# A change to a kernel

A Trainium2 kernel in raw Bass. Each change is traced through the code before it is run; then its result is given, and at the end why.

## The inputs

The reference program's inputs, by name, type and shape:

~~~text
x: float32 [384, 1024]
src: int32 [12288]
dst: int32 [12288]
edge_type_5: int32 [12288]
L0_gnn_edge_type_weights: float32 [4]
L0_gnn_wq: float32 [1024, 1024]
L0_gnn_bq: float32 [1024]
L0_gnn_wk: float32 [1024, 1024]
L0_gnn_bk: float32 [1024]
L0_gnn_wv: float32 [1024, 1024]
L0_gnn_bv: float32 [1024]
L0_gnn_wiq: float32 [1024, 1024]
L0_gnn_biq: float32 [1024]
L0_gnn_wik: float32 [1024, 1024]
L0_gnn_bik: float32 [1024]
L0_gnn_wiv: float32 [1024, 1024]
L0_gnn_biv: float32 [1024]
L0_gnn_wo: float32 [1024, 1024]
L0_gnn_bo: float32 [1024]
L0_mix_wq: float32 [1024, 1024]
L0_mix_wk: float32 [1024, 1024]
L0_mix_wv: float32 [1024, 1024]
L0_mix_wo: float32 [1024, 1024]
L0_mix_bo: float32 [1024]
L0_ffn_expert_sel: float32 [32, 1024]
L0_ffn_keys: float32 [32, 1024, 512]
L0_ffn_values: float32 [32, 512, 1024]
~~~

## The kernel

This version passes the check below. Parts that the changes do not touch are left out, as marked.

~~~python
from contextlib import ExitStack
import concourse.bass as bass
from concourse import mybir
F32 = mybir.dt.float32
FR = mybir.dt.float32r
F16 = mybir.dt.float16
BF = mybir.dt.bfloat16
I32 = mybir.dt.int32
U32 = mybir.dt.uint32
ACT = mybir.ActivationFunctionType
ALU = mybir.AluOpType
AX_X = mybir.AxisListType.X
P = 128
N = 384
NT = N // P
D = 1024
DC = D // P
H = 16
HD = D // H
E = 12288
EC = E // P
LAYERS = EC // 2
GROUPS = [0, 3, 1, 4, 2, 5]
GROUP = 16
FAR_EDGE = 1048576.0
NE = 32
ES = 512
EF = ES // P
TOPK = 4
HALF = 512
LANES = 64
SHARE = 32
WHOLE = NE // 2
FIXED = 8
LATE = NE - 4
SHARES_MAX = 44
TURNS_MAX = 1 + (SHARES_MAX + 3) // 4
SEATS = LATE + 4 * TURNS_MAX + 4
SLOTS = WHOLE + TURNS_MAX + 2
FAR = 4096.0
NOBODY = 2048.0
NEG = -1.0e30
EPS_LN = 1e-5
EPS_MIX = 1e-6
RAW = 4
SUB = 4
RING = 8
PTS = 4
PAIRS = H // 2
EARLY = 4
SPLIT_STEP = 8
STEPS = PAIRS * NT
XRING = 19
BLOCK = 4
LEAD = 3
BIAS_PIECES = 4
TABLE_AT = 6
GATE_PARTS = 3
MAGIC = 0x5F3759DF - 0x40000000 - 0x400000
PROJ = [("mq", "F"), ("mk", "T"), ("mv", "T"), ("v", "F"), ("mo", "T"), ("q", "F"), ("v2", "T"),
        ("k", "F"), ("q2", "F"), ("k2", "F"), ("o", "T")]
CHUNKS = 4 * len(PROJ)
SUBS = 2 * CHUNKS
COLS = ["bq", "bk", "bv", "biq", "bik"]
CONSTS_AT = [("ident", P), ("after", P), ("ones", P), ("pair", P), ("iota", N), ("layer", EC), ("own", 2 * NT), ("first", NE)]
N_CONST = 4
N_ROWS = 3
# ... lines 68 to 72 left out
    jobs, bank, signalled, sub, at = {}, 0, 0, 0, 0
# ... lines 74 to 93 left out
def gps_layer_kernel(nc, x, edges, etw, W, cols, rows, selT, keys, values, C, xt_dram, out):
# ... lines 95 to 97 left out
    with ctx:
        def sb(name, shape, dt):
            return ctx.enter_context(nc.sbuf_tensor(name, shape, dt))
        def sem(name):
            return ctx.enter_context(nc.semaphore(name))
        arena0 = (nc.sbuf_base + 31) // 32 * 32
        arena = sb("arena", [P, 3 * 6144 + 3 * 3072 + 32 + NT * N + D + 16 * D], F32)
        def at(name, shape, dt, off):
            return nc.alloc_sbuf_tensor_at(name, shape, dt, offset=arena0 + off)
        KB = 1024
        A0, A1, A2, F0, F1, F2 = 0, 24 * KB, 48 * KB, 72 * KB, 84 * KB, 96 * KB
        MASK = 108 * KB + 128
        BIV = MASK + NT * N * 4
        RAW_AT = BIV + 4 * KB
        WH_AT, WL_AT = RAW_AT + 32 * KB, RAW_AT + 48 * KB
# ... lines 113 to 144 left out
        at_place, before = list(range(XRING)), {}
# ... lines 146 to 149 left out
        late_table = F2 + 8 * KB
        xgT = [at(f"xgT{p}", [P, DC, P], F32, A2 + 16 * KB * (1 - p)) for p in range(2)]
        hT = [at(f"hT{p}", [P, EF, P], F32, (A2 + 20 * KB, late_table + 2 * KB)[p]) for p in range(2)]
        yh = at("yh", [P, 2, HALF], FR, A2 + 4 * KB)
        yl = at("yl", [P, 2, HALF], FR, A2 + 8 * KB)
        place = [at(f"place{p}", [P, N], FR, A2 + 12 * KB + 1536 * p) for p in range(2)]
        hsb = at("hsb", [P, ES], F32, A2 + 22 * KB)
        xt = at("xt", [P, NT, D], F32, F0)
        xtT = at("xtT", [P, DC, N], F32, A2 + 12 * KB)
        route = A2
        gates = at("gates", [P, NT, NE], F32, route)
# ... lines 161 to 174 left out
        tabf = at("tabf", [P, SLOTS], F32, late_table)
        tokf = at("tokf", [P, SLOTS], F32, late_table + 128)
        lane_less = at("lane_less", [P, LANES], F32, late_table + 3 * KB)
        rank01 = at("rank01", [P, NT, 2], F32, late_table + 3 * KB + 256)
        stack = at("stack", [P, NE], F32, late_table + 3 * KB + 384)
        parts = [at(f"parts{t}", [P, P], F32, late_table + 2 * KB + 512 * (t % 2)) for t in range(NT)]
        gate01 = at("gate01", [P, 1], F32, late_table + 3 * KB + 320)
        pair0 = at("pair0", [P, NT, P], F32, A2 + 20 * KB)
        m8 = at("m8", [P, NT, 8], F32, late_table + 256)
        pos = at("pos", [P, 4, NT * TOPK], F32, late_table + 384)
        gidx = at("gidx", [P, SLOTS], I32, late_table + 576)
        gate_rest = at("gate_rest", [P, 2, NT * TOPK], F32, late_table + 704)
        gate_bf = at("gate_bf", [P, NT * TOPK, GATE_PARTS], BF, late_table + 832)
# ... lines 188 to 202 left out
        plane = [nc.dram_tensor(f"plane{k}", (N * N, 1), F32).ap() for k in range(2)]
        key_dram = nc.dram_tensor("key_dram", (E, 1), F32).ap()
        plane_rows = [p.rearrange("(t p m) o -> p t (m o)", p=P, m=N) for p in plane]
        ident, after, ones = cst["ident"], cst["after"], cst["ones"]
# ... lines 207 to 225 left out
        banks = ctx.enter_context(nc.psum_tensor("ps", [P, 8, 512], F32))
        ps = [banks[:, b, :] for b in range(8)]
# ... lines 228 to 236 left out
        s_used = sem("s_used")
        s_bank = sem("s_bank")
        s_free = sem("s_free")
# ... lines 240 to 273 left out
        s_pto = sem("s_pto")
        s_pv = sem("s_pv")
        s_oh_hi = sem("s_oh_hi")
        s_o = sem("s_o")
        s_xt = sem("s_xt")
        s_xtt = sem("s_xtt")
        s_xtd = sem("s_xtd")
        s_r = sem("s_r")
        s_rv = sem("s_rv")
        s_xtc = sem("s_xtc")
        s_half = sem("s_half")
        s_zero = sem("s_zero")
        s_movable = sem("s_movable")
        s_gate = sem("s_gate")
# ... lines 288 to 290 left out
        s_pair0 = sem("s_pair0")
        s_rank01 = sem("s_rank01")
        s_stack = sem("s_stack")
        s_part = sem("s_part")
        s_parted = sem("s_parted")
        s_first = sem("s_first")
        s_gate0 = sem("s_gate0")
        s_in = sem("s_in")
        s_1s = sem("s_1s")
        s_ra = sem("s_ra")
        s_slots = sem("s_slots")
        s_seat = sem("s_seat")
        s_seats = sem("s_seats")
# ... lines 304 to 311 left out
        s_yh = sem("s_yh")
        s_yl = sem("s_yl")
# ... lines 314 to 320 left out
        def nth_split(s):
            return s + 1
        def unit_masked(u):
            return jobs["k21"]["first"] + u + 1 if u < EARLY else att_free + u + 1
        def normed_by_act(u):
            return u % (2 * NT) == 2 * NT - 1
        elu_banks = []
        def head_rows(side):
            return slice(HD * side, HD * side + HD)
        def exps(act, u):
            act.wait_ge(s_free, unit_masked(u))
            if u >= RING:
                act.wait_ge(s_t, u - RING + 1)
            nc.scalar.activation(pr[:, u % RING, :], sm[:, u % RING, :], ACT.Exp, scale=-1.0, bias=mx[:, 1, u:u + 1],
                                 accum_out=mx[:, 2, u:u + 1]).then_inc(s_e, 1)
        def attention_act(act, split_out):
            def normed(u):
                act.wait_ge(s_rv_a, u // 2 + 1)
                nc.scalar.activation(pr[:, u % RING, :], pr[:, u % RING, :], ACT.Copy, scale=mx[:, 3, u:u + 1]).then_inc(s_pa, 1)
            def turned_even(i):
                hp, n = i // NT, i % NT
                act.wait_ge(s_t, 2 * i + 1)
                if hp >= 2:
                    act.wait_ge(s_pv, hp - 1)
                nc.scalar.activation(pT[:, 2 * (hp % 2), :, n * P:(n + 1) * P],
                                     ps[4 + 2 * i % 3][:, 0:N].rearrange("p (c n) -> p c n", n=P), ACT.Copy).then_inc(s_pt, 1)
            def pair_hi(hp):
                act.wait_ge(s_pv, hp + 1)
                nc.scalar.activation(mbh[:, hp, :], ps[7][:, 0:N], ACT.Copy).then_inc(s_oh_hi, 1)
            for i in range(STEPS + 6):
                if 0 <= i - 3 < STEPS:
# ... lines 352 to 361 left out
        def edge_values(link):
            typ = ef[:, 2, :]
            link(nc.vector.tensor_scalar(code[:, :], typ, 0.0, w4[:, 4, 0:1], ALU.is_equal, ALU.mult))
            for k in range(1, 4):
                link(nc.vector.tensor_scalar(junk[:, 0:EC], typ, float(k), w4[:, 4, k:k + 1], ALU.is_equal, ALU.mult))
                link(nc.vector.tensor_tensor(code[:, :], code[:, :], junk[:, 0:EC], ALU.add))
        def masked(dve, u):
            dve.wait_ge(s_s, u + 1)
            if u >= RING:
                dve.wait_ge(s_e, u - RING + 1)
            nc.vector.tensor_tensor_reduce(out=sm[:, u % RING, :], in0=ps[u % 4][:, 0:N], in1=mask[:, u // 2 % NT, :], scale=-float(HD) ** -0.5,
                                           scalar=3.0e38, op0=ALU.add, op1=ALU.min, accum_out=mx[:, 1, u:u + 1])\
                .then_inc(s_free, 1)
        def inverse(dve, i):
            dve.wait_ge(s_e, 2 * i + 2)
            nc.vector.reciprocal(mx[:, 3, 2 * i:2 * i + 2], mx[:, 2, 2 * i:2 * i + 2]).then_inc(s_rv_a, 1)
        def attention_dve(dve, split_out):
            def turned_odd(i):
                hp, n = i // NT, i % NT
                dve.wait_ge(s_t, 2 * i + 2)
                if hp >= 2:
                    dve.wait_ge(s_pv, hp - 1)
                nc.vector.tensor_copy(pT[:, 2 * (hp % 2) + 1, :, n * P:(n + 1) * P],
                                      ps[4 + (2 * i + 1) % 3][:, 0:N].rearrange("p (c n) -> p c n", n=P)).then_inc(s_pto, 1)
            def pair_lo(hp):
                dve.wait_ge(s_oh_hi, hp + 1)
                nc.vector.tensor_tensor(mbl[:, hp, :], ps[7][:, 0:N], mbh[:, hp, :].bitcast(F32), ALU.subtract).then_inc(s_o, 1)
            for i in range(STEPS + 6):
                if EARLY // 2 <= i < STEPS:
# ... lines 391 to 401 left out
        def attention_pool(pool):
            for i in range(STEPS):
                pool.wait_ge(s_rv_a, i + 1)
                for u in (2 * i, 2 * i + 1):
                    if normed_by_act(u):
                        continue
                    nc.gpsimd.tensor_scalar(pr[:, u % RING, :], pr[:, u % RING, :], mx[:, 3, u:u + 1], None, ALU.mult).then_inc(s_p, 1)
# ... lines 409 to 422 left out
            def turn(u):
                if normed_by_act(u):
                    pe.wait_ge(s_pa, u // (2 * NT) + 1)
                else:
                    pe.wait_ge(s_p, u + 1 - u // (2 * NT))
                if u >= 3:
                    pe.wait_ge((s_pto, s_pt)[u % 2], (u - 1) // 2)
                for c in range(NT):
                    last = nc.tensor.transpose(ps[4 + u % 3][:, c * P:(c + 1) * P], pr[:, u % RING, c * P:(c + 1) * P], ident[:, :])
                last.then_inc(s_t, 1)
            def values_of(hp):
                pe.wait_ge(s_pt, NT * hp + NT)
                pe.wait_ge(s_pto, NT * hp + NT)
                if hp >= 1:
                    pe.wait_ge(s_o, hp)
                for c in range(NT):
                    for side in range(2):
                        h = 2 * hp + side
                        last = nc.tensor.matmul(ps[7][head_rows(side), 0:N], v2[:, c, h * HD:(h + 1) * HD], pT[:, h % PTS, c, :],
                                                start=(c == 0), stop=(c == NT - 1))
                last.then_inc(s_pv, 1)
# ... lines 444 to 463 left out
        def bank_filled(eng, j, b):
            if b == j["banks"] - 1 and j["sub_end"] > j["sub"]:
                eng.wait_ge(s_used, j["sub_end"])
            else:
                eng.wait_ge(s_bank, j["signals"] + b + 1)
        def split_early(name):
            k = order.index(name)
            return k + 1 == len(order) or jobs[order[k + 1]]["kind"] is not None
        def load_done(c):
            return 16 * (c // RAW + 1)
        def ring_landed(c, j):
            return 16 * (loads_before[c] + 1) + 16 * j
        def spent(c):
            return before[c] // 2 + 1
        def keys_at(s):
            return 8 * s - 4 if s >= 2 else 8 * s
        def values_at(s):
            return 8 * s + 8 if s == 1 or 2 <= s < WHOLE - 1 else 4 if s == 0 else 8 * WHOLE - 4
        put_banks, end_banks = (6, 7, 4, 5, 6, 7), (6, 7, 0, 1, 6, 7)
        share_keys, share_values = [8 * WHOLE - 20 + n for n in (0, 1, 8, 9)], [8 * WHOLE - 8 + n for n in (0, 1, 4, 5)]
        turn_banks, part_banks, logit_banks = [(3, 7), (0, 1), (2, 3)], (4, 7, 4), (5, 5, 7)
        o1_done = jobs["o1"]["first"] + att_units + 1
        @block.sync
        def _(sp):
            for t in range(NT):
                sp.dma_start(acc[:, t, :], x[t * P:(t + 1) * P, :]).then_inc(s_x[t], 16)
            sp.dma_start(ei[:, :, :], edges).then_inc(s_edges, 16)
# ... lines 491 to 499 left out
            def expert_chunks(src_ap, first_seat, c):
                e = [sp.value_load(slotx[0:1, q:q + 1], min_val=0, max_val=NE - 1) for q in (first_seat, first_seat + 1)]
                for half in range(2):
                    for side in range(2):
                        n = c + 2 * half + side
                        sp.wait_ge(s_spent, spent(n))
                        sp.dma_start(ring[at_place[n]], src_ap[bass.ds(e[side], 1), half].rearrange("a p k n -> p (a k) n"))\
                            .then_inc(s_ring[at_place[n]], 16)
            ahead = [src_ap[2 * s + side, half] for src_ap, s in ((keys, 0), (values, 0), (keys, 1), (keys, 2), (values, 1), (keys, 3))
                     for half in range(2) for side in range(2)]
            for c, chunk in enumerate(ahead):
# ... lines 511 to 513 left out
                    sp.wait_ge(s_t, 2 * STEPS)
                elif c == 7:
                    sp.wait_ge(s_pv, PAIRS)
                elif c in (11, 12):
                    sp.wait_ge(s_lo, nth_split(2 * (CHUNKS - RAW + c - 9) + 1))
                elif c == 17:
                    sp.wait_ge(s_first, 2)
                    sp.wait_ge(s_xtd, 16 * NT)
                elif c == 13:
                    sp.wait_ge(s_used, SUBS - 2)
                elif c == 15:
                    sp.wait_ge(s_used, SUBS)
                elif c >= XRING:
                    sp.wait_ge(s_spent, spent(c))
# ... lines 528 to 563 left out
        def _(pool):
# ... lines 565 to 570 left out
            def rows_of_keys(k):
                g = GROUP * GROUPS[k]
                pool.dma_start(key_rows[k % 3][:, :], key_dram[g * P:(g + GROUP) * P, :].rearrange("e o -> o e").to_broadcast([P, GROUP * P]))\
                    .then_inc(s_rowk[k % 3], 16)
# ... lines 575 to 623 left out
            def pool_wait(s, value):
                pool.wait_ge(s, value)
                pool.sem_inc(s_seen, 1)
            def gather(s, p, count):
                nc.gpsimd.tensor_copy(gcol[p][:, :], gidx[:, bass.ds(s, 1)]).then_inc(s_pch, 1)
                pool_wait(s_pch, count)
                nc.gpsimd.indirect_dma_start(xg, None, xt_dram, bass.IndirectOffsetOnAxis(gcol[p][:, :].bitcast(U32), 0),
                                             bounds_check=N - 1, oob_is_err=False).then_inc(s_g[p], 16)
            def row_out(t):
                pool.wait_ge(s_xt, (1, 2, 4)[t])
                pool.dma_start(xt_dram[t * P:(t + 1) * P, :], xt[:, t, :]).then_inc(s_xtd, 16)
            for t in range(2):
                row_out(t)
            pool.wait_ge(s_used, SUBS)
            nc.gpsimd.memset(small[:, 2, :], 0.0).then_inc(s_zero, 1)
            nc.gpsimd.tensor_scalar(small[:, 0, :], cst["iota"][:, 0:NE], FIXED - 0.5, None, ALU.is_ge).then_inc(s_movable, 1)
            nc.gpsimd.memset(xg, 0.0).then_inc(s_pch, 1)
            row_out(2)
            pool.wait_ge(s_pch, 1)
            pool.wait_ge(s_xtd, 16 * NT)
            pool.wait_ge(s_tab, 1)
            nc.gpsimd.indirect_dma_start(xg, None, xt_dram, bass.IndirectOffsetOnAxis(gidx[:, 1:2].bitcast(U32), 0),
                                         bounds_check=N - 1, oob_is_err=False).then_inc(s_g[1], 16)
            with pool.Fori(0, WHOLE // 2 - 1) as j:
                for p in range(2):
                    pool_wait(s_xT, 2 * j + p + 1)
# ... lines 650 to 660 left out
        def _(act):
            act.dma_start(call[:, 0:P], C["all"][:, 0:P]).then_inc(s_ident, 16)
            act.wait_ge(s_edges, 16)
            nc.scalar.activation(ef[:, 0:3, :], ei[:, :, :], ACT.Copy).then_inc(s_ef, 1)
            act.wait_ge(s_x[NT - 1], 16)
            act.dma_start(w4[:, 0, :], etw.to_broadcast([P, 4])).then_inc(s_const, 16)
# ... lines 667 to 671 left out
            def link(ins):
                chain[0] += 1
                ins.then_inc(s_ach, 1)
                act.wait_ge(s_ach, chain[0])
            def split(upto):
                for s in range(done[0], min(upto, SUBS)):
                    c = s // 2
                    act.wait_ge(s_load[c % RAW], load_done(c))
                    if s >= SUB:
                        act.wait_ge(s_used, s - SUB + 1)
                    nc.scalar.activation(wh[:, s % SUB], raw[:, c % RAW, 2 * (s % 2):2 * (s % 2) + 2, :], ACT.Copy)\
                        .then_inc(s_hi, 1)
                done[0] = max(done[0], min(upto, SUBS))
            def bank_of(j, b):
                return ps[4 * j["set"] + b]
# ... lines 687 to 690 left out
            act.wait_ge(s_keyt, 1)
            nc.scalar.activation(key_t[0:EC, :], ps[0][0:EC, 0:P], ACT.Copy).then_inc(s_keyc, 1)
            split(1)
            act.wait_ge(s_shift, 1)
            nc.scalar.activation(xn[:, NT - 1, 0:HALF], acc[:, NT - 1, 0:HALF], ACT.Identity, scale=mv2[:, NT - 1, 2:3],
                                 bias=mv2[:, NT - 1, 3:4]).then_inc(s_xn_a, 1)
            for name in order:
# ... lines 698 to 701 left out
                if name == "mq1":
                    act.wait_ge(s_spl, 1)
                    link(nc.scalar.activation(w4[:, 2, :], w4[:, 1, :], ACT.Exp, scale=-1.0))
                    nc.scalar.activation(w4[:, 3, :], w4[:, 2, :], ACT.Ln, bias=1.0).then_inc(s_ra, 1)
                if not name.startswith("xT"):
                    split(j["sub_end"] + LEAD + (1 if name == "mix2" else 0))
# ... lines 708 to 710 left out
                if name == "o1":
                    for to, what in ((after_h, after), (ones_h, ones), (iota_h, cst["iota"][:, 0:P])):
                        nc.scalar.activation(to, what, ACT.Copy).then_inc(s_half, 1)
                    nc.scalar.activation(rank_of_lane.rearrange("p (h a b) -> p h a b", h=P // SHARE, b=BLOCK),
                                         cst["iota"][:, 0:P].rearrange("p (h b a) -> p h a b", h=P // SHARE, b=BLOCK), ACT.Copy).then_inc(s_half, 1)
                oh_ = int(name[-1]) if name[-1].isdigit() else 0
                for b in range(j["banks"]):
# ... lines 718 to 723 left out
                    if base in ("xT", "mT"):
                        bank_filled(act, j, b)
                        if name == "mT0" and b == 0:
                            act.wait_ge(s_bias, BIAS_PIECES * (NT + 1))
                            act.wait_ge(s_init, 16 * 3 * NT)
                        nc.scalar.activation((xnh if base == "xT" else mbh)[:, 4 * oh_ + b, :], pb[:, 0:N], ACT.Copy).then_inc(s_ahi, 1)
                    elif base in into:
                        bank_filled(act, j, b)
# ... lines 732 to 736 left out
                    elif base in ("mq", "mk"):
# ... lines 738 to 742 left out
                        link(nc.scalar.activation(t, pb[:, 0:width], ACT.Relu, scale=-1.0))
                        nc.scalar.activation(t, t, ACT.Exp, scale=-1.0).then_inc(s_ahi, 1)
                        elu_banks.append(j["first"] + b)
            def turned_rows(t, half):
                act.wait_ge(s_xtt, 2 * t + half + 1)
                nc.scalar.activation(xtT[:, 4 * half:4 * half + 4, t * P:(t + 1) * P],
                                     ps[turn_banks[t][half]][:, :].rearrange("p (c t) -> p c t", t=P), ACT.Copy).then_inc(s_xtc, 1)
            def parts_out(t):
                act.wait_ge(s_part, t + 1)
                nc.scalar.activation(parts[t][:, :], ps[part_banks[t]][:, 0:P], ACT.Copy).then_inc(s_parted, 1)
            def gate_exp(t):
                act.wait_ge(s_r, t + 1)
                nc.scalar.activation(gates[:, t, :], ps[logit_banks[t]][:, NE * (t % 2):NE * (t % 2) + NE], ACT.Exp, scale=-1.0).then_inc(s_ra, 1)
            for half in range(2):
                turned_rows(0, half)
            turned_rows(1, 0)
            parts_out(0)
            turned_rows(1, 1)
            gate_exp(0)
            parts_out(1)
            gate_exp(1)
            turned_rows(2, 0)
            turned_rows(2, 1)
            parts_out(2)
            gate_exp(2)
            for half in range(2):
                act.wait_ge(s_first, half + 1)
                nc.scalar.activation(xgT[0][:, 4 * half:4 * half + 4, :], x_halves[half], ACT.Copy).then_inc(s_xa, 1)
            act.wait_ge(s_token, 1)
            act.wait_ge(s_in, 1)
            for t in range(NT):
                nc.scalar.activation(slot1h_h[:, t, :, :], inslot_h[:, t, :, :], ACT.Copy, scale=token[:, t:t + 1]).then_inc(s_1s, 1)
            def x_evict(s, p):
                act.wait_ge(s_xT, s)
                nc.scalar.activation(xgT[p][:, 0:4, :], x_halves[0], ACT.Copy).then_inc(s_xa, 1)
            def h_evict(s, gate=None, shared=False):
                if shared:
                    act.wait_ge(s_spent, 4 * s + 2)
                else:
                    act.wait_ge(s_spent, (2, 6)[s] if isinstance(s, int) and s < 2 else 4 * s)
                nc.scalar.activation(hsb[:, :], ps[0][:, :], ACT.Relu, scale=tabf[:, bass.ds(s, 1)] if gate is None else gate).then_inc(s_h, 1)
            def hT_evict(s, p):
                act.wait_ge(s_hT, s + 1)
                nc.scalar.activation(hT[p][:, :, :], ps[1][:, :].rearrange("p (c t) -> p c t", t=P), ACT.Copy).then_inc(s_he, 1)
            def y_hi(s, v, first=False, after_last=0):
                act.wait_ge(s_spent, 3 + v if first else 4 * s + 5 + v - after_last)
                if not first:
                    act.wait_ge(s_put, 6 * s - 3 + 3 * v)
                nc.scalar.activation(yh[:, v, :], ps[4 + v], ACT.Copy).then_inc(s_yh, 1)
            def act_slot(s, p, first=False, x_ahead=True):
                h_evict(s + 1)
                if x_ahead and not first:
                    x_evict(s + 2, p)
                hT_evict(s + 1, 1 - p)
                if x_ahead and first:
                    x_evict(s + 2, p)
                for v in range(2):
                    y_hi(s, v)
            act.wait_ge(s_first, 3)
            for side in range(2):
                half = slice(LANES * side, LANES * side + LANES)
                nc.scalar.activation(gate01[half, :], ps[1][half, 8 + side:9 + side], ACT.Copy).then_inc(s_gate0, 1)
            act.wait_ge(s_gate0, 2)
            h_evict(0, gate01[:, :])
            hT_evict(0, 0)
            act.wait_ge(s_slots, 1)
            y_hi(0, 0, first=True)
            act.wait_ge(s_gate, 1)
            y_hi(0, 1, first=True)
            x_evict(1, 1)
            act.wait_ge(s_gate, 2)
            h_evict(1)
            x_evict(2, 0)
# ... lines 816 to 832 left out
        def _(dve):
            chain = [0]
            def link(ins):
                chain[0] += 1
                ins.then_inc(s_dch, 1)
                dve.wait_ge(s_dch, chain[0])
            done = [0]
            units = [0]
            def same_keys(u):
                k, c = u // 4, u % 4
                if c == 0:
                    dve.wait_ge(s_rowk[k % 3], 16 * (k // 3 + 1))
                for q in range(4 * c, 4 * c + 4):
                    g = GROUP * GROUPS[k] + q
                    link(nc.vector.scalar_tensor_tensor(junk[:, :], key_rows[k % 3][:, q * P:(q + 1) * P], ef[:, 3, g:g + 1],
                                                        after[:, :], ALU.is_equal, ALU.mult, accum_out=dup[:, g:g + 1]))
                if c == 3:
                    gs = slice(GROUP * GROUPS[k], GROUP * GROUPS[k] + GROUP)
                    nc.vector.scalar_tensor_tensor(idx[:, gs], dup[:, gs], FAR_EDGE, ef[:, 3, gs], ALU.mult, ALU.add).then_inc(s_idx, 1)
            def split(upto):
                for s in range(done[0], min(upto, SUBS)):
                    dve.wait_ge(s_hi, nth_split(s))
                    nc.vector.tensor_tensor(wl[:, s % SUB], raw[:, (s // 2) % RAW, 2 * (s % 2):2 * (s % 2) + 2, :],
                                            wh[:, s % SUB].bitcast(F32), ALU.subtract).then_inc(s_lo, 1)
                    if s >= jobs["mq1"]["sub_end"]:
                        for u in range(units[0], min(units[0] + (2 if s == jobs["mk0"]["sub_end"] else 1), 4 * len(GROUPS))):
                            same_keys(u)
                            units[0] += 1
                done[0] = max(done[0], min(upto, SUBS))
            def row_stats(t, k):
                link(nc.vector.bn_stats(stats[:, t, k, :], acc[:, t, k * 512:(k + 1) * 512]))
            def norms(t0, t1, out_tile, done_sem, parts):
# ... lines 865 to 877 left out
                for t in range(t0, t1):
                    for k in range(parts):
                        cs = slice(k * width, (k + 1) * width)
                        nc.vector.tensor_scalar(out_tile[:, t, cs], acc[:, t, cs], mv2[:, t, 0:1], mv2[:, t, 2:3],
                                                ALU.subtract, ALU.mult).then_inc(done_sem, 1)
            for t in range(NT):
                dve.wait_ge(s_x[t], 16)
# ... lines 885 to 895 left out
            for t in range(NT - 1):
                nc.vector.tensor_scalar(xn[:, t, :], acc[:, t, :], mv2[:, t, 0:1], mv2[:, t, 2:3], ALU.subtract, ALU.mult).then_inc(s_xn, 1)
            nc.vector.tensor_scalar(xn[:, NT - 1, HALF:], acc[:, NT - 1, HALF:], mv2[:, NT - 1, 0:1], mv2[:, NT - 1, 2:3],
                                    ALU.subtract, ALU.mult).then_inc(s_xn, 1)
            def first_lo(kb, done_sem):
                dve.wait_ge(s_hi, nth_split(0))
                nc.vector.tensor_tensor(wl[:, 0, kb], raw[:, 0, kb, :], wh[:, 0, kb].bitcast(F32), ALU.subtract).then_inc(done_sem, 1)
            first_lo(0, s_lo_first)
            done[0] = 1
# ... lines 905 to 909 left out
            for name in order:
# ... lines 911 to 926 left out
                if name == "mk0":
                    dve.wait_ge(s_ra, 1)
                    link(nc.vector.tensor_scalar(diag[:, :], cst["own"][:, 0:NT], float(N + 1), None, ALU.mult))
                    link(nc.vector.scalar_tensor_tensor(w4[:, 4, :], w4[:, 0, :], 0.0, w4[:, 3, :], ALU.max, ALU.add))
# ... lines 931 to 1026 left out
            def step(ins):
                rv[0] += 1
                ins.then_inc(s_rv, 1)
            def steps_done():
                dve.wait_ge(s_rv, rv[0])
            def rlink(ins):
                step(ins)
                steps_done()
            iota = cst["iota"]
            def four(a, inner):
                return a.to_broadcast([P, NT, TOPK, inner])
            def sigmoid(t0, t1):
                dve.wait_ge(s_ra, t1 + 1)
                rlink(nc.vector.tensor_scalar(gates[:, t0:t1, :], gates[:, t0:t1, :], 1.0, None, ALU.add))
                rlink(nc.vector.reciprocal(gates[:, t0:t1, :], gates[:, t0:t1, :]))
                for t in range(t0, t1):
                    step(nc.vector.max(m8[:, t, :], gates[:, t, :]))
                steps_done()
            def choose(t0, t1):
                for t in range(t0, t1):
                    step(nc.vector.max_index(i8[:, t, :], m8[:, t, :], gates[:, t, :]))
                steps_done()
                rlink(nc.vector.tensor_copy(i8f[:, t0:t1, :], i8[:, t0:t1, :]))
                rlink(nc.vector.tensor_tensor(oh[:, t0:t1, :, :], iota[:, None, None, 0:NE].to_broadcast([P, t1 - t0, TOPK, NE]),
                                              i8f[:, t0:t1, 0:TOPK, None].to_broadcast([P, t1 - t0, TOPK, NE]), ALU.is_equal))
                nc.vector.tensor_reduce(member[:, t0:t1, :], oh[:, t0:t1, :, :].rearrange("p t k e -> p t e k"), AX_X, ALU.max).then_inc(s_mem, t1 - t0)
            def lanes_of_pair0(t0, t1, made):
                dve.wait_ge(s_rank01, made)
                rlink(nc.vector.scalar_tensor_tensor(rank01[:, t0:t1, :], member[:, t0:t1, 0:2], -float(LANES),
                                                     ps[1][:, 2 * t0:2 * t1].rearrange("p (t h) -> p t h", h=2), ALU.mult, ALU.add))
                nc.vector.tensor_tensor(pair0[:, t0:t1, :].rearrange("p t (h r) -> p t h r", r=LANES),
                                        lane_less[:, None, None, :].to_broadcast([P, t1 - t0, 2, LANES]),
                                        rank01[:, t0:t1, :, None].to_broadcast([P, t1 - t0, 2, LANES]), ALU.is_equal).then_inc(s_pair0, 1)
            sigmoid(0, 2)
            choose(0, 2)
# ... lines 1062 to 1072 left out
            def tiles(row):
                return row[:, None, :].to_broadcast([P, NT, NE])
# ... lines 1075 to 1136 left out
            rlink(nc.vector.tensor_copy(part[0], top))
            rlink(nc.vector.tensor_tensor(rest[0], top, part[0], ALU.subtract))
            rlink(nc.vector.tensor_copy(part[1], rest[0]))
            rlink(nc.vector.tensor_tensor(rest[1], rest[0], part[1], ALU.subtract))
            rlink(nc.vector.tensor_copy(part[2], rest[1]))
            rlink(nc.vector.tensor_scalar(slots[:, :], mores[:, NE - 1:NE], 7.0, None, ALU.add))
            dve.wait_ge(s_first, 3)
            dve.wait_ge(s_seats, 1)
            rlink(nc.vector.tensor_scalar(slotx[:, :], ps[7][:, 0:SEATS], float(NE - 1), None, ALU.min))
            nc.vector.tensor_single_scalar(slots[:, :], slots[:, :], 2, ALU.logical_shift_right).then_inc(s_slots, 1)
            dve.wait_ge(s_tab, 2)
            dve.wait_ge(s_xtd, 16 * NT)
            nc.vector.tensor_tensor(gate_parts[:, :, :, :],
                                    inslot_h.rearrange("p t k s -> p (t k) s")[:, :, None, :].to_broadcast([P, NT * TOPK, GATE_PARTS, SLOTS]),
                                    gate_bf[:, :, :, None].to_broadcast([P, NT * TOPK, GATE_PARTS, SLOTS]), ALU.mult).then_inc(s_gate, 1)
            dve.wait_ge(s_slots, 1)
            def x_evict(s, p):
                dve.wait_ge(s_xT, s)
                nc.vector.tensor_copy(xgT[p][:, 4:8, :], x_halves[1]).then_inc(s_xd, 1)
            def place_of(s, p):
                nc.vector.tensor_scalar(place[p][:, :], iota[:, :], tokf[:, bass.ds(s, 1)], None, ALU.is_equal).then_inc(s_place, 1)
            def y_lo(s, v):
                dve.wait_ge(s_yh, 2 * s + v + 1)
                nc.vector.tensor_tensor(yl[:, v, :], ps[4 + v], yh[:, v, :].bitcast(F32), ALU.subtract).then_inc(s_yl, 1)
            def y_add(s, g, bank):
                dve.wait_ge(s_put, 6 * s + g + 1)
                rows_of = acc[:, g % NT, g // NT * HALF:(g // NT + 1) * HALF]
                nc.vector.tensor_tensor(rows_of, ps[bank], rows_of, ALU.add).then_inc(s_add, 1)
            def dve_slot(s, p, x_ahead=True, adds=True):
                if adds:
                    for g in range(6):
                        y_add(s - 1, g, put_banks[g])
                if x_ahead:
                    x_evict(s + 2, p)
                place_of(s, p)
                for v in range(2):
                    y_lo(s, v)
            dve.wait_ge(s_r, NT + 4)
            nc.vector.tensor_reduce(tabf[:, :], ps[6][:, 0:GATE_PARTS * SLOTS].rearrange("p (r s) -> p s r", s=SLOTS), AX_X, ALU.add)\
                .then_inc(s_gate, 1)
            place_of(0, 0)
            y_lo(0, 0)
# ... lines 1179 to 1200 left out
        def _(pe):
            def mm3(o, ah, al, bh_, bl_, start, stop):
                nc.tensor.matmul(o, ah, bh_, start=start, stop=False)
                nc.tensor.matmul(o, ah, bl_, start=False, stop=False)
                return nc.tensor.matmul(o, al, bh_, start=False, stop=stop)
            def keep_turning(count):
                for _ in range(count):
                    nc.tensor.transpose(ps[7][:, 0:P], ident, ident)
            def keep_warm(count):
                for _ in range(count):
                    nc.tensor.matmul(ps[0][:, :], ones_h, after_h[:, None, :].to_broadcast([P, 4, P]), start=True, stop=True)
# ... lines 1212 to 1232 left out
            def mix_tile(t):
                j = jobs[f"mix{t}"]
                if t == 0:
                    pe.wait_ge(s_free, end["lin"])
                else:
                    pe.wait_ge(s_free, end[f"mix{t - 1}"])
                for c in range(DC):
                    to = ps[4 * j["set"] + c // 3]
                    last = nc.tensor.matmul(to[:, (c % 3) * (P + 2):(c % 3 + 1) * (P + 2)], mq[:, c, t * P:(t + 1) * P],
                                            kvks[:, c, :], start=True, stop=True)
                    if c % 3 == 2 or c == DC - 1:
                        last.then_inc(s_bank, 1)
# ... lines 1245 to 1254 left out
                    def turn_x(t, o):
                        return nc.tensor.transpose(ps[o][:, t * P:(t + 1) * P], xn[:, t, o * P:(o + 1) * P], ident)
# ... lines 1257 to 1356 left out
            def turn_rows(t, half):
                for b in range(4):
                    last = nc.tensor.transpose(ps[turn_banks[t][half]][:, b * P:(b + 1) * P], xt[:, t, (4 * half + b) * P:(4 * half + b + 1) * P],
                                               ident[:, :])
                last.then_inc(s_xtt, 1)
            def logit_parts(t):
                for c in range(0, DC, 4):
                    pe.wait_ge(s_xtc, 2 * t + c // 4 + 1)
                    for q in range(4):
                        last = nc.tensor.matmul(ps[part_banks[t]][NE * q:NE * q + NE, 0:P], sel[:, c + q, :], xtT[:, c + q, t * P:(t + 1) * P],
                                                start=(c == 0), stop=(c == DC - 4))
                last.then_inc(s_part, 1)
            def logits(t):
                pe.wait_ge(s_parted, t + 1)
                pe.wait_ge(s_stack, 1)
                col0 = NE * (t % 2)
                nc.tensor.matmul(ps[logit_banks[t]][:, col0:col0 + NE], parts[t][:, :], stack[:, :], start=True, stop=True).then_inc(s_r, 1)
            pe.wait_ge(s_free, o1_done)
            for t in range(2):
                pe.wait_ge(s_xt, t + 1)
                for half in range(2):
                    turn_rows(t, half)
            pe.wait_ge(s_free, o1_done + 1)
            logit_parts(0)
            logits(0)
            logit_parts(1)
            pe.wait_ge(s_ra, 2)
            logits(1)
            pe.wait_ge(s_half, 3)
            keep_warm(2)
            pe.wait_ge(s_xt, NT)
            turn_rows(2, 0)
            pe.wait_ge(s_xt, NT + 1)
            turn_rows(2, 1)
            logit_parts(2)
            pe.wait_ge(s_mem, 2)
            nc.tensor.matmul(ps[1][:, 0:2], after_h, member[:, 0, 0:2], start=True, stop=True)
            nc.tensor.matmul(ps[1][:, 2:4], ones_h, member[:, 0, 0:2], start=True, stop=False)
            nc.tensor.matmul(ps[1][:, 2:4], after_h, member[:, 1, 0:2], start=False, stop=True).then_inc(s_rank01, 1)
            logits(2)
            keep_warm(2)
            zero_h = small[:, 2, :].bitcast(F16)
            pe.wait_ge(s_zero, 1)
            for half in range(2):
                nc.tensor.matmul(x_halves[half][:, :, :], ones_h, zero_h[:, None, :].to_broadcast([P, 8, HD]), start=True, stop=False)
            def tokens_of_pair0(t):
                for c in range(DC):
                    last = nc.tensor.matmul(x_halves[c // 4][:, c % 4, :], xt[:, t, c * P:(c + 1) * P], pair0[:, t, :],
                                            start=False, stop=(t == NT - 1 and c % 4 == 3))
                    if t == NT - 1 and c % 4 == 3:
                        last.then_inc(s_first, 1)
            pe.wait_ge(s_pair0, 1)
            tokens_of_pair0(0)
            pe.wait_ge(s_mem, NT)
            for t, counted in ((0, ones_h), (1, ones_h), (2, after_h)):
                last = nc.tensor.matmul(ps[1][:, 4:6], counted, member[:, t, 0:2], start=(t == 0), stop=(t == NT - 1))
            last.then_inc(s_rank01, 1)
            for t in range(NT):
# ... lines 1415 to 1418 left out
                last = nc.tensor.matmul(ps[7][:, t * NE:NT * NE], ones_h, member[:, t - 1, None, :].to_broadcast([P, NT - t, NE]),
                                        start=False, stop=(t == NT - 1))
            last.then_inc(s_r, 1)
            tokens_of_pair0(1)
            pe.wait_ge(s_pair0, 2)
            tokens_of_pair0(2)
            for t in range(NT):
                last = nc.tensor.matmul(ps[1][:, 8:10], pair0[:, t, :], gates[:, t, 0:2], start=(t == 0), stop=(t == NT - 1))
            last.then_inc(s_first, 1)
            def token_table():
                for q in range(NT * TOPK):
                    if q % TOPK == 0:
                        pe.wait_ge(s_1s, q // TOPK + 1)
                        pe.wait_ge(s_1h, q // TOPK + 1)
                    last = nc.tensor.matmul(ps[5][:, 0:SLOTS], lane1h_h[:, q, :], slot1h_h[:, q // TOPK, q % TOPK, :],
                                            start=(q == 0), stop=(q == NT * TOPK - 1))
                last.then_inc(s_r, 1)
            def seats_row():
                pe.wait_ge(s_seat, 2)
                for k in range(2):
                    last = nc.tensor.matmul(ps[7][:, 0:SEATS], expert_of[:, k:k + 1].to_broadcast([P, P]), ident[:, 0:SEATS],
                                            start=(k == 0), stop=(k == 1))
                last.then_inc(s_seats, 1)
            def gate_table():
                pe.wait_ge(s_gate, 1)
                for q in range(NT * TOPK):
                    last = nc.tensor.matmul(ps[6][:, 0:GATE_PARTS * SLOTS], lane1h_h[:, q, :], gate_parts[:, q, :, :].rearrange("p r s -> p (r s)"),
                                            start=(q == 0), stop=(q == NT * TOPK - 1))
                last.then_inc(s_r, 1)
            def two_experts(c, to, what, k, kc, first, fin):
                for side in range(2):
                    half = slice(LANES * side, LANES * side + LANES)
                    if kc == 0:
                        pe.wait_ge(s_ring[at_place[c + side]], ring_landed(c + side, 0))
                    last = nc.tensor.matmul(to[half, :], what[:, k, half], ring[at_place[c + side]][:, kc, :], start=first, stop=fin)
                if kc == 3:
                    last.then_inc(s_spent, 1)
            def shared(places, to, what, half, i, first, fin):
                for k in range(4):
                    for q in range(4):
                        n = places[q] + 2 * half
                        lanes = slice(SHARE * q, SHARE * q + SHARE)
                        if k == 0:
                            pe.wait_ge(s_ring[at_place[n]], ring_landed(n, i))
                        last = nc.tensor.matmul(to[lanes, :], what[:, k, lanes], ring[at_place[n]][:, k, :],
                                                start=(first and k == 0), stop=(fin and k == 3))
                last.then_inc(s_spent, 1)
# ... lines 1466 to 1479 left out
            def put(s, g, p, bank):
                v, t = g // NT, g % NT
                if g == 0:
                    pe.wait_ge(s_place, s + 1)
                if t == 0:
                    pe.wait_ge(s_yl, 2 * s + v + 1)
                to = place[p][:, t * P:(t + 1) * P]
                nc.tensor.matmul(ps[bank], to, yh[:, v, :], start=True, stop=False)
                nc.tensor.matmul(ps[bank], to, yl[:, v, :], start=False, stop=True).then_inc(s_put, 1)
            def put_block(s, p, where=put_banks, groups=range(6)):
                for g in groups:
                    if g in (0, 1) and (not isinstance(s, int) or s >= 1):
                        pe.wait_ge(s_add, 6 * s - 1 + g)
                    if g >= 4:
                        pe.wait_ge(s_add, 6 * s - 3 + g)
                    put(s, g, p, where[g])
# ... lines 1496 to 1510 left out
            def do_values(s, p, v):
                if v == 0:
                    pe.wait_ge(s_he, s + 1)
                if v == 1 and isinstance(s, int) and s == 0:
                    pe.wait_ge(s_tab, 2)
                if not isinstance(s, int) or s >= 1:
                    pe.wait_ge(s_add, 6 * s - 3 + v)
                for k in range(EF):
                    two_experts(values_at(s) + 2 * v, ps[4 + v], hT[p], k, k, k == 0, k == EF - 1)
            def x_T(s, p, landed):
                pe.wait_ge(s_g[p], landed)
                pe.wait_ge(s_xa, s + 1)
                if not isinstance(s, int) or s >= 2:
                    pe.wait_ge(s_xd, s - 1)
                for b in range(DC):
                    last = nc.tensor.transpose(ps[2 + b // 4][:, (b % 4) * P:(b % 4 + 1) * P], xg[:, b * P:(b + 1) * P], ident[:, :])
                last.then_inc(s_xT, 1)
            def h_T(s):
                pe.wait_ge(s_h, s + 1)
                if not isinstance(s, int) or s >= 1:
                    pe.wait_ge(s_he, s)
                for b in range(EF):
                    last = nc.tensor.transpose(ps[1][:, b * P:(b + 1) * P], hsb[:, b * P:(b + 1) * P], ident[:, :])
                last.then_inc(s_hT, 1)
            def pe_slot(s, p):
                do_keys(s + 1, 1 - p)
                if s == 1:
                    h_T(s + 1)
                else:
                    put_block(s - 1, 1 - p)
                x_T(s + 2, p, 16 * ((s + 3) // 2))
                if s >= 2:
                    h_T(s + 1)
                for v in range(2):
                    do_values(s, p, v)
# ... lines 1546 to 1568 left out
def kernel(**inputs):
# ... lines 1570 to 1575 left out
    def given(name, a):
        a = _np.ascontiguousarray(a)
        arrays["in_" + name] = a
        return nc.dram_tensor("in_" + name, a.shape, _mybir.dt.from_np(a.dtype), kind="ExternalInput").ap()
    a = {k: _np.asarray(v) for k, v in inputs.items()}
    def edge_layout(v):
        return v.reshape(EC, P).T
    def weight_layout(w):
        return w.T.reshape(2, 4, P, 2, HALF).transpose(3, 0, 2, 1, 4).reshape(4, P, 4, HALF)
# ... lines 1585 to 1587 left out
    W = {n: given("w_" + n, weight_layout(a[names[n]])) for n, _ in PROJ}
# ... lines 1589 to 1596 left out
    consts = {
        "ident": _np.eye(P), "after": p[None, :] > p[:, None], "ones": _np.ones((P, P)),
        "pair": (p[None, :] // HD) == (p[:, None] // HD), "iota": _np.tile(_np.arange(N), (P, 1)),
        "layer": _np.tile(4 * (_np.arange(EC) % LAYERS) + 32, (P, 1)), "own": _np.concatenate([tok, FAR - tok], axis=1),
        "first": _np.tile(P * _np.arange(NE), (P, 1)),
    }
    C = {"all": given("c_all", _np.concatenate([_np.asarray(consts[n]).astype(f4) for n, _ in CONSTS_AT], axis=1))}
    C["iotah"] = given("c_iotah", consts["iota"].astype(_np.float16))
    xt_dram = nc.dram_tensor("xt_dram", (N, D), F32).ap()
    out = nc.dram_tensor("out_dram", (N, D), F32, kind="ExternalOutput").ap()
# ... lines 1607 to 1612 left out
~~~

## The check

Each version is built for the chip and then run in the instruction-level simulator with its race detector on. The run must end, and the outputs must be finite and agree with the reference within bounds. A version can fail by a data race, a semaphore race, a deadlock, NaN or inf, wrong values, a read of memory that it has not written, or a refusal by the build. The simulator fills memory that was never written with NaN and refuses most reads of bytes that still belong to an earlier tile.

## Change 1, to the kernel above

~~~diff
--- before.py
+++ after.py
@@ -178,7 +178,6 @@
         rank01 = at("rank01", [P, NT, 2], F32, late_table + 3 * KB + 256)
         stack = at("stack", [P, NE], F32, late_table + 3 * KB + 384)
         parts = [at(f"parts{t}", [P, P], F32, late_table + 2 * KB + 512 * (t % 2)) for t in range(NT)]
-        gate01 = at("gate01", [P, 1], F32, late_table + 3 * KB + 320)
         pair0 = at("pair0", [P, NT, P], F32, A2 + 20 * KB)
         m8 = at("m8", [P, NT, 8], F32, late_table + 256)
         pos = at("pos", [P, 4, NT * TOPK], F32, late_table + 384)
@@ -277,7 +276,8 @@
         s_o = sem("s_o")
         s_xt = sem("s_xt")
         s_xtt = sem("s_xtt")
-        s_xtd = sem("s_xtd")
+        s_xtd = [sem(f"s_xtd{t}") for t in range(NT)]
+        s_rows01 = sem("s_rows01")
         s_r = sem("s_r")
         s_rv = sem("s_rv")
         s_xtc = sem("s_xtc")
@@ -294,7 +294,6 @@
         s_part = sem("s_part")
         s_parted = sem("s_parted")
         s_first = sem("s_first")
-        s_gate0 = sem("s_gate0")
         s_in = sem("s_in")
         s_1s = sem("s_1s")
         s_ra = sem("s_ra")
@@ -481,7 +480,7 @@
             return 8 * s + 8 if s == 1 or 2 <= s < WHOLE - 1 else 4 if s == 0 else 8 * WHOLE - 4
         put_banks, end_banks = (6, 7, 4, 5, 6, 7), (6, 7, 0, 1, 6, 7)
         share_keys, share_values = [8 * WHOLE - 20 + n for n in (0, 1, 8, 9)], [8 * WHOLE - 8 + n for n in (0, 1, 4, 5)]
-        turn_banks, part_banks, logit_banks = [(3, 7), (0, 1), (2, 3)], (4, 7, 4), (5, 5, 7)
+        turn_banks, part_banks, logit_banks = [(3, 7), (0, 1), (2, 3)], (4, 7, 4), (5, 7, 7)
         o1_done = jobs["o1"]["first"] + att_units + 1
         @block.sync
         def _(sp):
@@ -517,8 +516,12 @@
                 elif c in (11, 12):
                     sp.wait_ge(s_lo, nth_split(2 * (CHUNKS - RAW + c - 9) + 1))
                 elif c == 17:
+                    sp.wait_ge(s_rows01, 1)
+                    for t in range(2):
+                        sp.wait_ge(s_xtd[t], 16)
+                elif c == 18:
                     sp.wait_ge(s_first, 2)
-                    sp.wait_ge(s_xtd, 16 * NT)
+                    sp.wait_ge(s_xtd[2], 16)
                 elif c == 13:
                     sp.wait_ge(s_used, SUBS - 2)
                 elif c == 15:
@@ -631,7 +634,7 @@
                                              bounds_check=N - 1, oob_is_err=False).then_inc(s_g[p], 16)
             def row_out(t):
                 pool.wait_ge(s_xt, (1, 2, 4)[t])
-                pool.dma_start(xt_dram[t * P:(t + 1) * P, :], xt[:, t, :]).then_inc(s_xtd, 16)
+                pool.dma_start(xt_dram[t * P:(t + 1) * P, :], xt[:, t, :]).then_inc(s_xtd[t], 16)
             for t in range(2):
                 row_out(t)
             pool.wait_ge(s_used, SUBS)
@@ -640,7 +643,8 @@
             nc.gpsimd.memset(xg, 0.0).then_inc(s_pch, 1)
             row_out(2)
             pool.wait_ge(s_pch, 1)
-            pool.wait_ge(s_xtd, 16 * NT)
+            for t in range(NT):
+                pool.wait_ge(s_xtd[t], 16)
             pool.wait_ge(s_tab, 1)
             nc.gpsimd.indirect_dma_start(xg, None, xt_dram, bass.IndirectOffsetOnAxis(gidx[:, 1:2].bitcast(U32), 0),
                                          bounds_check=N - 1, oob_is_err=False).then_inc(s_g[1], 16)
@@ -756,10 +760,10 @@
             for half in range(2):
                 turned_rows(0, half)
             turned_rows(1, 0)
+            turned_rows(1, 1)
             parts_out(0)
-            turned_rows(1, 1)
+            parts_out(1)
             gate_exp(0)
-            parts_out(1)
             gate_exp(1)
             turned_rows(2, 0)
             turned_rows(2, 1)
@@ -788,7 +792,10 @@
                 act.wait_ge(s_spent, 3 + v if first else 4 * s + 5 + v - after_last)
                 if not first:
                     act.wait_ge(s_put, 6 * s - 3 + 3 * v)
-                nc.scalar.activation(yh[:, v, :], ps[4 + v], ACT.Copy).then_inc(s_yh, 1)
+                    nc.scalar.activation(yh[:, v, :], ps[4 + v], ACT.Copy).then_inc(s_yh, 1)
+                else:
+                    act.wait_ge(s_gate, 2)
+                    nc.scalar.activation(yh[:, v, :], ps[4 + v], ACT.Copy, scale=tabf[:, 0:1]).then_inc(s_yh, 1)
             def act_slot(s, p, first=False, x_ahead=True):
                 h_evict(s + 1)
                 if x_ahead and not first:
@@ -798,12 +805,7 @@
                     x_evict(s + 2, p)
                 for v in range(2):
                     y_hi(s, v)
-            act.wait_ge(s_first, 3)
-            for side in range(2):
-                half = slice(LANES * side, LANES * side + LANES)
-                nc.scalar.activation(gate01[half, :], ps[1][half, 8 + side:9 + side], ACT.Copy).then_inc(s_gate0, 1)
-            act.wait_ge(s_gate0, 2)
-            h_evict(0, gate01[:, :])
+            h_evict(0, 1.0)
             hT_evict(0, 0)
             act.wait_ge(s_slots, 1)
             y_hi(0, 0, first=True)
@@ -1140,12 +1142,10 @@
             rlink(nc.vector.tensor_tensor(rest[1], rest[0], part[1], ALU.subtract))
             rlink(nc.vector.tensor_copy(part[2], rest[1]))
             rlink(nc.vector.tensor_scalar(slots[:, :], mores[:, NE - 1:NE], 7.0, None, ALU.add))
-            dve.wait_ge(s_first, 3)
             dve.wait_ge(s_seats, 1)
             rlink(nc.vector.tensor_scalar(slotx[:, :], ps[7][:, 0:SEATS], float(NE - 1), None, ALU.min))
             nc.vector.tensor_single_scalar(slots[:, :], slots[:, :], 2, ALU.logical_shift_right).then_inc(s_slots, 1)
             dve.wait_ge(s_tab, 2)
-            dve.wait_ge(s_xtd, 16 * NT)
             nc.vector.tensor_tensor(gate_parts[:, :, :, :],
                                     inslot_h.rearrange("p t k s -> p (t k) s")[:, :, None, :].to_broadcast([P, NT * TOPK, GATE_PARTS, SLOTS]),
                                     gate_bf[:, :, :, None].to_broadcast([P, NT * TOPK, GATE_PARTS, SLOTS]), ALU.mult).then_inc(s_gate, 1)
@@ -1157,7 +1157,11 @@
                 nc.vector.tensor_scalar(place[p][:, :], iota[:, :], tokf[:, bass.ds(s, 1)], None, ALU.is_equal).then_inc(s_place, 1)
             def y_lo(s, v):
                 dve.wait_ge(s_yh, 2 * s + v + 1)
-                nc.vector.tensor_tensor(yl[:, v, :], ps[4 + v], yh[:, v, :].bitcast(F32), ALU.subtract).then_inc(s_yl, 1)
+                if isinstance(s, int) and s == 0:
+                    nc.vector.scalar_tensor_tensor(yl[:, v, :], ps[4 + v], tabf[:, 0:1], yh[:, v, :].bitcast(F32), ALU.mult, ALU.subtract)\
+                        .then_inc(s_yl, 1)
+                else:
+                    nc.vector.tensor_tensor(yl[:, v, :], ps[4 + v], yh[:, v, :].bitcast(F32), ALU.subtract).then_inc(s_yl, 1)
             def y_add(s, g, bank):
                 dve.wait_ge(s_put, 6 * s + g + 1)
                 rows_of = acc[:, g % NT, g // NT * HALF:(g // NT + 1) * HALF]
@@ -1378,9 +1382,8 @@
                     turn_rows(t, half)
             pe.wait_ge(s_free, o1_done + 1)
             logit_parts(0)
+            logit_parts(1)
             logits(0)
-            logit_parts(1)
-            pe.wait_ge(s_ra, 2)
             logits(1)
             pe.wait_ge(s_half, 3)
             keep_warm(2)
@@ -1394,17 +1397,19 @@
             nc.tensor.matmul(ps[1][:, 2:4], ones_h, member[:, 0, 0:2], start=True, stop=False)
             nc.tensor.matmul(ps[1][:, 2:4], after_h, member[:, 1, 0:2], start=False, stop=True).then_inc(s_rank01, 1)
             logits(2)
-            keep_warm(2)
             zero_h = small[:, 2, :].bitcast(F16)
             pe.wait_ge(s_zero, 1)
             for half in range(2):
                 nc.tensor.matmul(x_halves[half][:, :, :], ones_h, zero_h[:, None, :].to_broadcast([P, 8, HD]), start=True, stop=False)
+            keep_warm(1)
             def tokens_of_pair0(t):
                 for c in range(DC):
                     last = nc.tensor.matmul(x_halves[c // 4][:, c % 4, :], xt[:, t, c * P:(c + 1) * P], pair0[:, t, :],
                                             start=False, stop=(t == NT - 1 and c % 4 == 3))
                     if t == NT - 1 and c % 4 == 3:
                         last.then_inc(s_first, 1)
+                if t == 1:
+                    last.then_inc(s_rows01, 1)
             pe.wait_ge(s_pair0, 1)
             tokens_of_pair0(0)
             pe.wait_ge(s_mem, NT)
@@ -1422,9 +1427,6 @@
             tokens_of_pair0(1)
             pe.wait_ge(s_pair0, 2)
             tokens_of_pair0(2)
-            for t in range(NT):
-                last = nc.tensor.matmul(ps[1][:, 8:10], pair0[:, t, :], gates[:, t, 0:2], start=(t == 0), stop=(t == NT - 1))
-            last.then_inc(s_first, 1)
             def token_table():
                 for q in range(NT * TOPK):
                     if q % TOPK == 0:
~~~

### Trace

1. The diff in order.
   - `gate01` and `s_gate0` go.
   - `s_xtd` becomes three semaphores, and `s_rows01` is new.
   - `logit_banks` goes from (5,5,7) to (5,7,7).
   - SP: chunk 17 waits on `s_rows01` and `s_xtd[0..1]`; chunk 18 waits on `s_first` 2 and `s_xtd[2]`.
   - Pool: `row_out` increments `s_xtd[t]`; the gather waits on all three.
   - ACT: `turned_rows(1,1)` and `parts_out(1)` move earlier.
   - ACT: `y_hi` with `first` waits for `s_gate` 2 and scales by `tabf[:,0:1]`; `h_evict(0, 1.0)` drops the gate.
   - DVE: the waits on `s_first` 3 and `s_xtd` go; `y_lo(0,v)` multiplies by `tabf`.
   - PE: `logit_parts(1)` precedes `logits(0)`; the `s_ra` 2 wait goes; `keep_warm` shrinks and moves; `s_rows01` is incremented; the `ps[1][:, 8:10]` matmuls go.

2. Bank 7 in the router. Does `logit_parts(1)` overwrite bank 7 before `turned_rows(0,1)` has read it? `logit_parts(0)` waits for `s_xtc` 1 and 2, and the second is that read. `logit_parts(1)` then waits for 3 and 4. ACT now issues all four turns first, so counts 3 and 4 do not depend on `parts_out`. There is no cycle: PE issues its four `turn_rows` before any logits.

3. `logits(1)` writes `ps[7][:, 32:64]`, in the bank where part 1 lay. It waits for `s_parted` 2, and `parts_out(1)` is the second increment, so that read is complete. The dropped `s_ra` 2 wait protected bank 5 while `gate_exp(0)` read it. `logits(1)` no longer touches bank 5, so the wait has no object.

4. `logits(2)` writes `ps[7][:, 0:32]` while `gate_exp(1)` may read columns 32:64 of the same bank. The Trainium skill's PSUM page makes that a collision even on disjoint columns. PE passes `pe.wait_ge(s_mem, 2)` just before. That +2 comes from `choose(0, 2)`, which follows `sigmoid(0, 2)`, and that waits for `s_ra` 3. `s_ra` is 1 from the mq1 branch, 2 after `gate_exp(0)` and 3 after `gate_exp(1)`. The read has therefore finished. The `start=True` clear harms nothing, since no group is open there. The later bank 7 matmuls sit behind `s_mem` NT, hence behind `gate_exp(2)`.

5. The `parts` buffers: 0 and 2 share an address. `parts_out(2)` waits for `s_part` 3, from a PE matmul issued after `logits(0)`; the skill states that matmuls complete in program order. Bank 4 is reused by `logit_parts(2)` after `logits(0)` waited for `s_parted` 1. `keep_warm(1)` writes bank 0, whose last reader `turned_rows(1,0)` was counted by `s_xtc` 3.

6. Ring and xt. `xt` occupies F0 to F0+12 KB, 4 KB a row; a ring chunk is 4*512*4 = 8 KB. The new waits fit chunk 17 on rows 0 and 1 and chunk 18 from row 2. The placement of the ring chunks is left out (lines 113 to 144), so that is not confirmed. For those rows, `s_rows01` is on the last matmul of `tokens_of_pair0(1)`; earlier PE readers complete before it, and `s_xtd[0]` and `s_xtd[1]` cover the outgoing DMAs. Row 2 has `s_first` 2 and `s_xtd[2]`. Each `s_xtd[t]` receives a single +16, so a wait for 16 has one meaning. `s_rows01` is incremented once, by t=1 only.

7. DVE without `s_first` 3. `slotx` reads `ps[7]` behind `s_seats`. The old third increment closed matmuls that read `gates` and `pair0`; those are deleted. PE reads of `xt` and `pair0` precede `seats_row` if it is called after its definition, and it is defined after `tokens_of_pair0(2)`, so `s_seats` covers them.
   Does `gate_parts` overlay `xt`, which would need the dropped `s_xtd`? Its address is in lines left out. If chunks 17 and 18 cover all of `xt`, as the new waits suggest, such a table would already have been overwritten by loads that never wait for its reader. Nothing printed shows that overlap, and no fault can be rested on it.

8. ACT without `s_first` 3. `h_evict(0, 1.0)` waits for `s_spent` 2, so PE has passed its `xtT` and token matmuls before `hsb` (A2+22 KB) is written. `hT[0]` at A2+20 KB covers `pair0`; `hT_evict(0,0)` waits for `s_hT` 1, later on PE than the pair matmuls. Bank 1 is written by `h_T(0)`; its DVE reader `lanes_of_pair0` ended before `s_pair0` 2, which PE awaited.

9. Deadlock question: `y_hi(0,0)` now needs `s_gate` 2, and `x_evict(1,1)` stands behind it. `s_gate` 1 is `gate_parts`, needing `s_tab` 2 and `s_seats`; `s_gate` 2 is the tabf reduce, needing `s_r` NT+4 from `gate_table`. ACT's own inputs to the tables, `slot1h_h` via `s_1s`, are issued earlier.
   Could PE place `gate_table` after `do_keys(1)`? The call order is left out. Yet DVE's printed stream has every `x_evict` after the reduce, so the upper half of `xgT[1]` already could not exist before `gate_table` ran. Likewise `put(0)` needs `s_yl`, produced after that reduce, and `x_T(2)` needs `s_xd` 1. PE work ahead of `gate_table` cannot depend on these in the passing order, so the stronger ACT wait adds no cycle visible here.

10. Arithmetic. Is moving the gate past the second matmul exact enough? Sigmoid gates are positive, so relu(g*h) = g*relu(h), and the second product is linear per lane. `place_of(0,0)` uses `tokf` column 0, so `tabf` column 0 describes the same lanes. Empty lanes hold zeros from the zero matmul, times a table sum of 0: finite. The three bf16 parts are the gate used for every other slot.
    `y_lo` forms ps*g - yh, matching yh = FR(ps*g). It has one PSUM tensor, one SBUF tensor and an SBUF [P,1] scalar, all starting at partition 0, which is legal. `y_lo(0,v)` waits for `s_yh`, incremented after ACT waited for `s_gate` 2, so the same-engine read of `tabf` is ordered too.

11. Bank reuse after `y_hi`: `put` to bank 4 (g=2) follows the `s_yl` 1 wait, and bank 5 (g=3) waits for `s_yl` 2. Later `y_hi` calls keep their old path through the `if not first` branch. `tabf` has no other printed writer in between.

12. Weighing: no printed line yields a fault. The riskiest new access is `logits(2)` writing bank 7 beside `gate_exp(1)`, closed by `pe.wait_ge(s_mem, 2)` through `s_ra` 3. The residual doubt is the hidden placement of ring chunks 17 and 18 and of `gate_parts`. The forecast is a pass.

Verdict before the run: it passes the check (chance of passing: 80 in 100).

### Result

The version passed the check. It also gave the right result on a Trainium2 chip.

## Why change 1 passed

A near version failed with a data race:

~~~text
PsumBankConflict: PSUM bank conflict (core 0): PE WRITE(ps) and the earlier DVE READ(ps) both use PSUM bank 6, partitions 0-31, and nothing orders them: the earlier instruction is DVE instruction #540 and engine PE is only synchronized with DVE instructions through #539.
Prior Instruction I-4156 : DVE TensorTensor wait:S[s_used]>=88 out=[dt.float32@acc_set+2560:[[3072, 128], [1, 512]]] in=[dt.float32@ps_set+3072:[[4096, 128], [1, 512]], dt.float32@acc_set+2560:[[3072, 128], [1, 512]]] op=AluOpType.add  update:S[s_free]++1
[cut]
~~~

From that version to this one:

~~~diff
--- before.py
+++ after.py
@@ -481,5 +481,5 @@
         put_banks, end_banks = (6, 7, 4, 5, 6, 7), (6, 7, 0, 1, 6, 7)
         share_keys, share_values = [8 * WHOLE - 20 + n for n in (0, 1, 8, 9)], [8 * WHOLE - 8 + n for n in (0, 1, 4, 5)]
-        turn_banks, part_banks, logit_banks = [(3, 7), (0, 1), (2, 3)], (4, 7, 4), (5, 6, 7)
+        turn_banks, part_banks, logit_banks = [(3, 7), (0, 1), (2, 3)], (4, 7, 4), (5, 7, 7)
         o1_done = jobs["o1"]["first"] + att_units + 1
         @block.sync
~~~

The easiest break was `logits(1)`. The change drops `pe.wait_ge(s_ra, 2)` and moves its output off bank 5, where `gate_exp(0)` may still read `logits(0)`. The new bank needs every earlier reader ordered before PE's write.

Bank 7, set by `(5, 7, 7)`, has that order. `turn_rows(0, 1)` already writes it behind `o1_done`. `logit_parts(0)` waits for `s_xtc` 2, the read of that turn. `logit_parts(1)` fills the bank, and `logits(1)` waits in `pe.wait_ge(s_parted, t + 1)` for 2, the increment of `parts_out(1)`.

The near version differs only in `(5, 6, 7)`. Its message names DVE #540, a read at `ps_set+3072`, which is 6*512, bank 6. It adds into `acc_set+2560`, row 2, second half, and increments `s_free`. PE was ordered only through #539. The PE instruction is cut off, but the one differing line moves no PE write except that of `logits(1)`, so it is the writer; its last printed `s_free` wait is `o1_done + 1`, and it stands ahead of `pe.wait_ge(s_xt, NT)`.

The deciding rule, in the message and the PSUM page, is that two engines on one bank and quadrant must be ordered; the page adds that this holds even at different columns.

The trace in hindsight. The forecast was right. Step 3 decided it: `s_parted` 2 makes bank 7 free for `logits(1)`, and the dropped `s_ra` wait loses its object with bank 5. Step 4's count of `s_ra` to 3 also holds for `logits(2)`. The trace did not ask about o1's late `acc` adds, the reader that caught bank 6; in bank 7 the unchanged `turn_rows(0, 1)` already stood behind `o1_done`. Steps 6 and 7 rested on the unprinted placement of ring chunks and `gate_parts`, and step 9 on the unprinted call order of `gate_table`; step 4's last sentence needs the unprinted second `choose` call. The pass, in the simulator and on the chip, settles those doubts for this run.

To carry over. When a matmul output moves to another PSUM bank or a wait on its old bank is dropped, list the new bank's last readers on every engine, the previous phase's evictions included, and find the PE wait that counts each one.
